# A change to a kernel

A Trainium2 kernel in Tile. Each change is traced through the code before it is run; then its result is given, and at the end why.

## The inputs

From the reference program:

~~~python
kernel_name = 'mk_adj_preln_d4_adj_256_f066d0'
~~~

The reference program's inputs, by name, type and shape:

~~~text
x: float32 [128, 64, 256]
adj: float32 [64, 64]
L0_gnn_Wg0: float32 [256, 256]
L0_gnn_bg0: float32 [256]
L0_gnn_Wg1: float32 [256, 256]
L0_gnn_bg1: float32 [256]
L0_gnn_Wih: float32 [4, 1024, 256]
L0_gnn_Whh: float32 [4, 1024, 256]
L0_gnn_bih: float32 [4, 1024]
L0_gnn_bhh: float32 [4, 1024]
L1_gnn_W1: float32 [512, 256]
L1_gnn_b1: float32 [512]
L1_gnn_g1: float32 [512]
L1_gnn_be1: float32 [512]
L1_gnn_W2: float32 [256, 512]
L1_gnn_b2: float32 [256]
L1_gnn_g2: float32 [256]
L1_gnn_be2: float32 [256]
L2_gnn_W: float32 [3, 256, 256]
L2_gnn_bias: float32 [256]
L3_gnn_Wqkv: float32 [256, 768]
L3_gnn_Wo: float32 [256, 256]
~~~

## The kernel

This version passes the check below. Parts that the changes do not touch are left out, as marked.

~~~python
from contextlib import ExitStack
import concourse.bass as bass
import concourse.tile as tile
from concourse import mybir
from concourse.bass import ts
from concourse.masks import make_identity
from concourse._compat import with_exitstack
F32 = mybir.dt.float32
AF = mybir.ActivationFunctionType
ALU = mybir.AluOpType
AX = mybir.AxisListType
P = 128
EPS = 1e-5
NEG = -1e30
@with_exitstack
def kernel_body(ctx: ExitStack, tc: tile.TileContext, a: dict, out: bass.AP):
    nc = tc.nc
    x = a["x"]
    B, T, D = x.shape
    NT = B * T
    KC = D // P
    SUP = 512
    NS = NT // SUP
    Q = SUP // P
    GRP = 2048
    NG = NT // GRP
    GB = GRP // T
    SG = GRP // SUP
    H1 = a["W1T"].shape[1]
    HC = H1 // P
    NL = a["WihT"].shape[0]
    G4 = a["WihT"].shape[2]
    NM = G4 // P
    assert T == 64 and D == 256 and NT % GRP == 0
    def rows(t):
        return t.rearrange("b t d -> (b t) d").rearrange("(s q p) d -> s p q d", p=P, q=Q)
    x_r, out_r = rows(x), rows(out)
    ctx.enter_context(tc.manual_schedule())
    const = ctx.enter_context(tc.tile_pool(name="const", bufs=1))
    psum = ctx.enter_context(tc.tile_pool(name="psum", bufs=8, space=bass.MemoryType.PSUM))
    lns = ctx.enter_context(tc.tile_pool(name="lns", bufs=3))
    dram = ctx.enter_context(tc.tile_pool(name="dram", bufs=1, space=bass.MemoryType.DRAM))
    hpool = ctx.enter_context(tc.tile_pool(name="hpool", bufs=1))
    lstm = ExitStack()
    lwb = lstm.enter_context(tc.tile_pool(name="lwb", bufs=1))
    def other_end(name, bufs):
        scope = ExitStack()
        return scope, scope.enter_context(tc.tile_pool(name=name, bufs=bufs, side="right"))
# ... lines 49 to 51 left out
    def bank():
        return psum.tile([P, 512], F32, tag="ps", name="ps")
    def load_const(name, src, shape, pool=const, queue=nc.sync):
        t = pool.tile(shape, F32, tag=name, name=name)
        queue.dma_start(t, src)
        return t
    def row_bcast(name, src, n, pool=const, queue=nc.sync):
        return load_const(name, bass.AP(tensor=src.tensor, offset=src.offset, ap=[[0, P], [1, n]]),
                          [P, n], pool, queue)
    def weight(name, src, pool=const, queue=nc.sync):
        k, m = src.shape
        return load_const(name, src.rearrange("(c p) m -> p c m", p=P), [P, k // P, m], pool, queue)
    ident = const.tile([P, P], F32, tag="ident", name="ident")
    make_identity(nc, ident)
    ones = first.tile([P, P], F32, tag="ones", name="ones")
    nc.gpsimd.memset(ones, 1.0)
    mhalf = const.tile([P, 8], F32, tag="mhalf", name="mhalf")
    nc.gpsimd.memset(mhalf, -0.5)
    def block_diag(name, src):
        t = first.tile([P, P], F32, tag=name, name=name)
        nc.vector.memset(t, 0.0)
        for r in range(0, P, T):
            nc.scalar.dma_start(t[r : r + T, r : r + T], src)
        return t
# ... lines 76 to 79 left out
    warm = const.tile([P, 1], F32, tag="warm", name="warm")
    nc.scalar.activation(warm, mhalf[:, 0:1], AF.Relu)
    con = {}
    def more_constants():
        con["wg1"] = weight("wg1", a["Wg1"], first)
        con["bg1"] = load_const("bg1", a["bg1"], [P, KC], first)
        con["bih"] = load_const("bih", a["bih"], [P, NL, NM])
        con["bhh"] = load_const("bhh", a["bhh"], [P, NL, NM])
        con["bn1"] = load_const("bn1", a["bn1"], [P, 3, HC])
        con["bn2"] = load_const("bn2", a["bn2"], [P, 3, KC])
        con["w1"] = weight("w1", a["W1T"])
    lbias = const.tile([P, NL, NM], F32, tag="lbias", name="lbias")
    rs_col = const.tile([P, 1], F32, tag="rs_col", name="rs_col")
    rsb = first.tile([P, D], F32, tag="rsb", name="rsb")
    rs_row = first.tile([P, P], F32, tag="rs_row", name="rs_row")
    ahT = const.tile([P, P], F32, tag="ahT", name="ahT")
    deg = const.tile([P, 4], F32, tag="deg", name="deg")
    adj3 = const.tile([P, 3, P], F32, tag="adj3", name="adj3")
    smask = const.tile([P, P], F32, tag="smask", name="smask")
    def row_sums():
        nc.vector.reduce_sum(rs_col, adj_bd, axis=AX.X)
        nc.vector.tensor_scalar_mul(rsb, bg0, rs_col)
        ps = bank()
        nc.tensor.matmul(ps[:, :P], ones, adjT_bd, start=True, stop=True)
        nc.vector.tensor_copy(rs_row, ps[:, :P])
    def adjacencies():
        nc.vector.tensor_add(lbias, con["bih"], con["bhh"])
        scr = first.tile([P, P], F32, tag="scr", name="scr")
# ... lines 108 to 116 left out
        dd = first.tile([P, P], F32, tag="dd", name="dd")
# ... lines 118 to 123 left out
        nc.gpsimd.affine_select(smask, adj_bd, pattern=[[-1, P]], base=0, channel_multiplier=1,
                                compare_op=ALU.is_ge, fill=NEG)
        nc.vector.memset(smask[T:P, 0:T], NEG)
        return dd
    def normalize(dd):
        ps = bank()
        nc.tensor.matmul(ps[:, :P], ones, dd, start=True, stop=True)
        nc.vector.scalar_tensor_tensor(ahT, ahT, deg[:, 3:4], ps[:, :P], op0=ALU.mult, op1=ALU.mult)
    def bcast_q(t):
        return t[:, None, :].to_broadcast([P, Q, t.shape[1]])
    def norm_of(pool, src):
        st = pool.tile([P, Q, 6], F32, tag="ln_st", name="ln_st")
        mv = pool.tile([P, Q, 2], F32, tag="ln_mv", name="ln_mv")
        rn = pool.tile([P, 2, Q], F32, tag="ln_rn", name="ln_rn")
        for q in range(Q):
            nc.vector.bn_stats(st[:, q, :], src[:, q, :])
            nc.vector.bn_aggr(mv[:, q, :], st[:, q, :])
        nc.vector.tensor_scalar_add(rn[:, 0, :], mv[:, :, 1], EPS)
        nc.gpsimd.tensor_tensor(rn[:, 0, :], rn[:, 0, :], mhalf[:, :Q], ALU.pow)
        nc.vector.scalar_tensor_tensor(rn[:, 1, :], mv[:, :, 0], -1.0, rn[:, 0, :],
                                       op0=ALU.mult, op1=ALU.mult)
        return rn
    def normalize_relu(h, src, rn):
        for q in range(Q):
            nc.scalar.activation(h[:, q, :], src[:, q, :], AF.Relu,
                                 bias=rn[:, 1, q : q + 1], scale=rn[:, 0, q : q + 1])
    def layernorm_relu(pool, src, tag="ln_h", bufs=None):
        rn = norm_of(pool, src)
        h = pool.tile([P, Q, D], F32, tag=tag, name=tag, bufs=bufs)
        normalize_relu(h, src, rn)
        return h
    def aggregate(pool, h, mT, tag, bufs=None):
        g = pool.tile([P, KC, SUP], F32, tag=tag, name=tag, bufs=bufs)
        for c in range(KC):
            p_ = bank()
            for q in range(Q):
                nc.tensor.matmul(p_[:, ts(q, P)], h[:, q, ts(c, P)], mT, start=True, stop=True)
            nc.vector.tensor_copy(g[:, c, :], p_)
        return g
    def to_token_major(src, add, dst):
        for q2 in range(0, Q, 2):
            p_ = bank().rearrange("p (q d) -> p q d", q=2)
            for q in range(2):
                for c in range(KC):
                    nc.tensor.transpose(p_[:, q, ts(c, P)], src(c, q2 + q), ident)
            nc.vector.tensor_add(dst[:, q2 : q2 + 2, :], add[:, q2 : q2 + 2, :], p_)
    hT = [(hpool if g < NG - 1 else hlast).tile([P, KC, GRP], F32, tag=f"hT{g}", name=f"hT{g}")
          for g in range(NG)]
    def place(s):
        return hbuf[s // SG], (s % SG) * SUP
    def graphs(s, c):
        v = hT[s // SG][:, c, :].rearrange("p (t b) -> p b t", b=GB)
        b = (s % SG) * (SUP // T)
        return v[:, b : b + SUP // T, :]
    def pipelined(gens, skew, live=()):
        gens, live, r = list(gens), list(live), 0
        while gens or live:
            if gens and r % skew == 0:
                live.insert(0, gens.pop(0))
            live = [g for g in live if next(g, "end") != "end"]
            r += 1
    A11, A12, A21, A22, S1, S2, S4 = range(7)
    S3 = A21
    OF = (None, A11, A12, S4, A22, S1, S2, S3)
    def load_lstm(src, tag, pool):
        w = pool.tile([P, 7, 4, P], F32, tag=tag, name=tag)
        v = src.rearrange("(c p) (g h m) -> h c p g m", p=P, g=4, m=P)
        for h in range(2):
            for c in range(2):
                nc.sync.dma_start(w[:, 2 * h + c], v[h, c])
        return w
    def weight_sums(w):
        g = nc.gpsimd
        g.tensor_add(w[:, S1], w[:, A21], w[:, A22])
        g.tensor_sub(w[:, S2], w[:, S1], w[:, A11])
        g.tensor_sub(w[:, S3], w[:, A11], w[:, A21])
        g.tensor_sub(w[:, S4], w[:, A12], w[:, S2])
    GATES = (("i", 0, AF.Sigmoid), ("g", 2, AF.Tanh), ("f", 1, AF.Sigmoid), ("o", 3, AF.Sigmoid))
    with tc.tile_pool(name="pa", bufs=2) as pa, tc.tile_pool(name="pax", bufs=3) as pax:
        def graph_part(s):
            xt = pax.tile([P, Q, D], F32, tag="xt", name="xt")
# ... lines 205 to 223 left out
            h1 = pa.tile([P, Q, D], F32, tag="h1", name="h1")
# ... lines 225 to 236 left out
            for o in range(KC):
# ... lines 238 to 241 left out
                t = pa.tile([P, SUP], F32, tag="h2", name="h2")
# ... lines 243 to 250 left out
    x1d = [dram.tile([P, Q, D], F32, tag=f"x1d{s}", name=f"x1d{s}") for s in range(NS)]
    pb, front, early = [], ExitStack(), [None] * 3
    def zslot(s, c):
        g, c0 = place(s)
        return g[:, c, c0 : c0 + SUP] if c < KC else zb[s][:, c - KC, :]
    def yslot(s, o):
        n, c = {(0, 0): (0, 0), (1, 1): (0, 1), (1, 0): (1, 1), (0, 1): (1, 0)}[s % 2, o]
        return zslot(s - s % 2 + n, c)
    def first_product(s):
        xt = pb[0].tile([P, Q, D], F32, tag="xt", name="xt")
# ... lines 261 to 263 left out
        hs = pb[0].tile([P, KC * SUP], F32, tag="hs", name="hs")
# ... lines 265 to 270 left out
        rn = norm_of(lns, xt)
# ... lines 272 to 276 left out
        ag = aggregate(pb[0], h, ahT, "ag", 2)
# ... lines 278 to 290 left out
    lg = lstm.enter_context(tc.tile_pool(name="lg", bufs=1))
    lh1 = lstm.enter_context(tc.tile_pool(name="lh1", bufs=1))
    even_state = ExitStack()
    lh0 = even_state.enter_context(tc.tile_pool(name="lh0", bufs=1))
    events = []
    def at(t, fn, *args):
        events.append((t, len(events), fn, args))
    def wide(v):
        return v.rearrange("p (w b) -> p w b", b=GB)
    def cols(blk, c, p, j):
        g, w0, n = blk
        v = hT[g][:, c, :].rearrange("p (t b) -> p t b", b=GB)
        return v[:, w0 * p + j : (w0 + n - 1) * p + j + 1 : p, :]
    def pairs_of(p):
        nw = T // p
        per = 512 // GB
        nblk = -(-nw // per)
        cut = [i * nw // nblk for i in range(nblk + 1)]
        parts = [(w0, w1 - w0) for w0, w1 in zip(cut, cut[1:])]
        if nblk % 2 == 0 and nw % nblk == 0:
            return [[(g, *w) for w in parts[k : k + 2]] for g in range(NG)
                    for k in range(0, nblk, 2)]
        return [[(g + d, *w) for d in range(2)] for g in range(0, NG, 2) for w in parts]
    def input_sums(st, j):
        b = [[cols(blk, c, st["p"], j) for c in range(KC)] for blk in st["blk"]]
        t = st["tx"] = []
        for k in range(4):
            t.append(wide(lg.tile([P, 512], F32, tag=f"tx{k}", name="tx")[:, : st["N"]]))
            yield nc.vector.tensor_sub(t[k], *((b[1][0], b[0][0]), (b[1][1], t[0]),
                                               (b[1][1], b[1][0]), (b[0][1], t[1 % len(t)]))[k])
    def state(st, n, h_of_o, last, j):
        o, tanh_c = (r["G"] for r in h_of_o)
        if last:
            for c in range(KC):
                nc.vector.tensor_mul(cols(st["blk"][n], c, st["p"], j),
                                     wide(o[:, n, c, : st["N"]]), wide(tanh_c[:, n, c, : st["N"]]))
            return
        if n == 0:
            st["h"] = st["pool"].tile([P, 2, KC, 512], F32, tag="h", name="h")
        nc.vector.tensor_mul(st["h"][:, n, :, : st["N"]], o[:, n, :, : st["N"]],
                             tanh_c[:, n, :, : st["N"]])
    def state_sums(st, engine):
        N = st["N"]
        t = st["th"] = st["pool"].tile([P, 3, 512], F32, tag="th", name="th")
        h = st["h"][:, :, :, :N]
        yield engine.tensor_sub(t[:, 0, :N], h[:, 1, 0], h[:, 0, 0])
        yield engine.tensor_sub(t[:, 1, :N], h[:, 1, 1], t[:, 0, :N])
        yield engine.tensor_sub(h[:, 1, 0], h[:, 1, 1], h[:, 1, 0])
        yield engine.tensor_sub(t[:, 2, :N], h[:, 0, 1], t[:, 1, :N])
    def gate(t0, st, j, l, w, gi, fn):
        N = st["N"]
# ... lines 342 to 358 left out
        def slot(n, hc):
            return r["G"][:, n, hc, :N]
        def new():
            r["G"] = lg.tile([P, 2, KC, 512], F32, tag="gate", name="gate", bufs=5)
        def act(n, hc, bank_=None):
            m = gi * KC + hc
            to = r["G"][:, :, hc, :N] if n is None else slot(n, hc)
            nc.scalar.activation(to, r[bank_][:, :N] if bank_ else to, fn,
                                 bias=lbias[:, l, m : m + 1])
        def add(n, hc, bank_):
            nc.vector.tensor_add(slot(n, hc), slot(n, hc), r[bank_][:, :N])
        def copy(op, n, hc, bank_):
            op(slot(n, hc), r[bank_][:, :N])
        at(t0 - 0.01, new)
# ... lines 373 to 382 left out
        at(t0 + 13.2, act, None, 0)
        at(t0 + 14.2, act, 0, 1, "a")
        return r, t0 + 15
    def both(fn, st, *tiles):
        def one(n):
            fn(*((t["G"] if isinstance(t, dict) and "G" in t else st["c"])[:, n, :, : st["N"]]
                 for t in tiles))
        return one
    def tanh_of(o_, c):
        nc.scalar.activation(o_, c, AF.Tanh)
    def step(t0, st, j, last, l, w, short_next):
        p = st["p"]
        u = 1 / 1.72 if j else 1 / 0.86
        sums = input_sums(st, j)
        for k in (-0.7, 0.1, 6.3, 7.1):
            at(t0 + k, next, sums)
        g, end, t = {}, {}, t0
        for name, gi, fn in GATES:
            if j or name != "f":
                g[name], end[name] = gate(t, st, j, l, w, gi, fn)
                t += 7
        if j == 0:
            def new_cell():
                st["c"] = st["pool"].tile([P, 2, KC, 512], F32, tag="cell", name="cell")
            e = end["g"]
            at(e - 0.01, new_cell)
            for n in range(2):
                at(e + 0.1 * n, both(nc.gpsimd.tensor_mul, st, "c", g["i"], g["g"]), n)
            squash, g["t"] = both(tanh_of, st, g["g"], "c"), g["g"]
            ready = e + 3.5 * u, e + 6.0 * u
            h_at = t + 13.3
        else:
            mul = both(nc.gpsimd.tensor_mul, st, g["g"], g["i"], g["g"])
            keep = both(nc.gpsimd.tensor_mul, st, "c", g["f"], "c")
            plus = both(nc.gpsimd.tensor_add, st, "c", "c", g["g"])
            keep_, plus_ = keep, plus
            e, when, h_at = end["f"], (0, 6 * u, 11 * u), t + 8.6
            if short_next:
                keep_ = both(nc.vector.tensor_mul, st, "c", g["f"], "c")
                plus_ = both(nc.vector.tensor_add, st, "c", "c", g["g"])
                when, h_at = (0.4, 11.0, 12.0), t + 14.3
            for n in range(2):
                at(end["g"] + 0.1 * n, mul, n)
                at(e + when[0] * n, (keep, keep_)[n], n)
                at(e + when[0] * n + 0.1, (plus, plus_)[n], n)
            squash, g["t"] = both(tanh_of, st, g["f"], "c"), g["f"]
            ready = e + when[1], e + when[2]
        for n in range(2):
            at(ready[n], squash, n)
            at(h_at + 0.8 * n, state, st, n, (g["o"], g["t"]), last, j)
        if not last:
            sums = state_sums(st, nc.vector if j else nc.gpsimd)
            for k in range(4):
                at(h_at + 1.6 + k * 0.8, next, sums)
        return t
    wt = {l: ([], []) for l in range(NL)}
    def load(l, which):
        src, tag = (a["WihT"], "wih") if which == 0 else (a["WhhT"], "whh")
        wt[l][which].append(load_lstm(src[l], tag, lwb if which or l % 2 else lwa))
    t = 0.0
    wt[0][0].append(wih0[0])
    for p in range(1, NL + 1):
        l = p - 1
        if p < NL:
            at(t + 7.5, load, l + 1, 0)
            at(t + (40 if p == 1 else 64), lambda l=l: weight_sums(wt[l + 1][0][0]))
        if p > 1:
            at(t + 7.5, load, l, 1)
        whh_due = p > 1
        pairs = pairs_of(p)
        for k in range(0, len(pairs), 2):
            sts = [{"blk": blk, "N": blk[0][2] * GB, "p": p, "pool": pool}
                   for blk, pool in zip(pairs[k : k + 2], (lh0, lh1))]
            for j in range(p):
                for st in sts:
                    if j and whh_due:
                        whh_due = False
                        at(t - 6, lambda l=l: weight_sums(wt[l][1][0]))
                    turn = j == p - 1 and 1 < p < NL and k + 2 >= len(pairs)
                    t = step(t, st, j, j == p - 1, l, wt[l], turn)
    t -= 28
    def make_room():
        even_state.close()
        odd_weights.close()
        pb.append(front.enter_context(tc.tile_pool(name="pb", bufs=3, side="right",
                                                   reuse_waits="tile")))
    def begin(s):
        early[s] = first_product(s)
        next(early[s])
    at(t + 8.4, make_room)
    for s, times in enumerate(((10.5, 12.5, 16.5, 28.3), (11.5, 22.3, 26.2, 31), (13, 33, 36.5))):
        at(t + times[0], begin, s)
        for when in times[1:]:
            at(t + when, lambda s: next(early[s]), s)
    for _, _, fn, args in sorted(events, key=lambda e: e[:2]):
        fn(*args)
    lstm.close()
    def bn_coeffs(pool, co, stats, c0, c1, prm, name):
        n = c1 - c0
        mv = pool.tile([P, n, 2], F32, tag=f"{name}mv{c0}", name=f"{name}mv")
        for c in range(n):
            nc.vector.bn_aggr(mv[:, c, :], stats[:, c0 + c, :, :].rearrange("p s k -> p (s k)"))
        scale, shift, v = (co[:, k, c0:c1] for k in range(3))
        nc.vector.tensor_scalar_add(v, mv[:, :, 1], EPS)
        nc.gpsimd.tensor_tensor(v, v, mhalf[:, :n], ALU.pow)
        nc.vector.tensor_mul(scale, v, prm[:, 1, c0:c1])
        nc.vector.tensor_mul(shift, mv[:, :, 0], scale)
        nc.vector.tensor_sub(shift, prm[:, 2, c0:c1], shift)
    co1 = const.tile([P, 3, HC], F32, tag="co1", name="co1")
    co2 = const.tile([P, 3, KC], F32, tag="co2", name="co2")
    spare = ctx.enter_context(tc.tile_pool(name="spare", bufs=1, reuse_waits="tile"))
    hbuf = [spare.tile([P, KC, GRP], F32, tag="hS", name="hS"), *hT]
    with tc.tile_pool(name="pz", bufs=1, reuse_waits="tile") as pz:
        w2 = pz.tile([P, 7, 2, P], F32, tag="w2", name="w2")
        for o in range(2):
            for c in range(2):
                nc.sync.dma_start(w2[:, 2 * o + c], a["W2T"].rearrange(
                    "(k c p) (o m) -> o c p k m", c=2, p=P, m=P)[o, c])
        zb = [pz.tile([P, HC - KC, SUP], F32, tag=f"z{s}", name=f"z{s}") for s in range(NS)]
        st1 = pz.tile([P, HC, NS, 6], F32, tag="st1", name="st1")
        st2 = pz.tile([P, KC, NS, 6], F32, tag="st2", name="st2")
        gens = [*early, *(first_product(s) for s in range(3, NS))]
        next(gens[3])
        next(gens[0])
        pipelined(gens[4:], 1, gens[3::-1])
        front.close()
        last.close()
        late = ctx.enter_context(tc.tile_pool(name="late", bufs=1, side="right", reuse_waits="tile"))
        wl2 = [weight(f"wl2_{k}", a["W"][k], late) for k in range(3)]
        bl2 = row_bcast("bl2", a["bias"], D, late)
        wqk = late.tile([P, KC, D], F32, tag="wqk", name="wqk")
        wvo = late.tile([P, KC, D], F32, tag="wvo", name="wvo")
        wqkv = weight("wqkv", a["Wqkv"], late)
        wo = weight("wo", a["Wo"], late)
        events = []
        def second_product(i, tp):
            t0 = 7.0 * i
            tt, banks = {}, {}
            def z(n, c):
                return zslot(2 * i + n, c)
            def relu(n, c):
                if i == 0 and n == 1 and c % 2 == 0:
                    nc.vector.tensor_scalar(z(n, c), z(n, c), co1[:, 0, c : c + 1],
                                            co1[:, 1, c : c + 1], op0=ALU.mult, op1=ALU.add)
                    nc.vector.tensor_scalar_max(z(n, c), z(n, c), 0.0)
                else:
                    nc.scalar.activation(z(n, c), z(n, c), AF.Relu, bias=co1[:, 1, c : c + 1],
                                         scale=co1[:, 0, c : c + 1])
            def sums(name, k, engine):
                if name != "T3" and name not in tt:
                    tt[name] = tp.tile([P, 2, SUP], F32, tag=name, name=name)
                b11, b21, b12, b22 = (z(n, 2 * k + c) for n in range(2) for c in range(2))
                if name == "T1":
                    engine.tensor_sub(tt["T1"][:, k], b12, b11)
                elif name == "T2":
                    engine.tensor_sub(tt["T2"][:, k], b22, tt["T1"][:, k])
                elif name == "T3":
                    engine.tensor_sub(b12, b22, b12)
                else:
                    engine.tensor_sub(tt["T4"][:, k], b21, tt["T2"][:, k])
            def product(name, j, ks=(0, 1)):
                new = name not in banks
                if new:
                    banks[name] = bank()
                for k in ks:
                    x_ = (z(0, 2 * k), z(0, 2 * k + 1), z(1, 2 * k + 1),
                          *(tt[v][:, k] if v in tt else None for v in ("T4", "T1", "T2")),
                          z(1, 2 * k))[j - 1]
                    nc.tensor.matmul(banks[name], w2[:, OF[j], k, :], x_, start=(new and k == 0),
                                     stop=(k == 1), skip_group_check=True)
            def evict(to, o, name):
                nc.scalar.activation(to, banks[name], AF.Identity, bias=con["bn2"][:, 0, o : o + 1])
            def add(to, src, name):
                nc.vector.tensor_add(to, src, banks[name])
            def y(n, o):
                return yslot(2 * i + n, o)
            def stats(n, o):
                nc.vector.bn_stats(st2[:, o, 2 * i + n, :], y(n, o))
            def at(t, fn, *args):
                events.append((t0 + t, len(events), fn, args))
            for k, (n, c) in enumerate(((0, 1), (0, 0), (0, 3), (0, 2), (1, 0), (1, 2), (1, 1), (1, 3))):
                at((-6.3, -5.8, -5.3, -4.4, -3.9, -3.4, -2.4, -1.9)[k], relu, n, c)
            for k, engine in enumerate((nc.vector, nc.gpsimd if i else nc.vector)):
                for name, t in (("T1", -2.8), ("T2", 0.1), ("T3", 0.6), ("T4", 1.6)):
                    at(t, sums, name, k, engine)
            for t, name, j in ((0, "c", 2), (1, "a", 1), (3, "b", 5), (5, "a", 6), (9, "a", 7),
                               (11, "b", 3), (13, "a", 4)):
                if i == 0 and t < 2:
                    at(t, product, name, j, (0,))
                    at(t + 1.1, product, name, j, (1,))
                else:
                    at(t, product, name, j)
            at(2.2, lambda: evict(y(0, 0), 0, "a"))
            at(3.1, lambda: add(y(0, 0), y(0, 0), "c"))
            at(3.6, stats, 0, 0)
            at(4, lambda: evict(y(1, 1), 1, "b"))
            at(6, lambda: evict(tt["T2"][:, 0], 0, "a"))
            at(10, lambda: add(y(1, 1), y(1, 1), "a"))
            at(10.5, stats, 1, 1)
            at(12, lambda: add(y(1, 0), tt["T2"][:, 0], "b"))
            at(12.5, stats, 1, 0)
            at(14.2, lambda: evict(y(0, 1), 1, "a"))
            at(15, stats, 0, 1)
        with tc.tile_pool(name="tp", bufs=2, reuse_waits="tile") as tp:
            for i in range(NS // 2):
                second_product(i, tp)
            for _, _, fn, args in sorted(events, key=lambda e: e[:2]):
                fn(*args)
        bn_coeffs(lns, co2, st2, 0, KC, con["bn2"], "bn2")
        wT = late.tile([P, 3 * KC, D], F32, tag="wT", name="wT")
        for k in range(3):
            p_ = bank().rearrange("p (d c) -> p d c", d=KC)
            for d in range(KC):
                for c in range(KC):
                    nc.tensor.transpose(p_[:, d, ts(c, P)], wqkv[:, c, ts(k * KC + d, P)], ident)
            nc.scalar.copy(wT[:, k * KC : (k + 1) * KC, :], p_)
        def weight_product(left, right, to):
            p_ = bank().rearrange("p (c m) -> p c m", c=KC)
            for c in range(KC):
                for d in range(KC):
                    nc.tensor.matmul(p_[:, c, :], wT[:, left * KC + d, ts(c, P)], right[:, d, :],
                                     start=(d == 0), stop=(d == KC - 1))
            nc.scalar.copy(to, p_)
        weight_product(0, wT[:, KC : 2 * KC, :], wqk)
    with tc.tile_pool(name="pc", bufs=2, reuse_waits="tile") as pc, \
            tc.tile_pool(name="pc1", bufs=1, reuse_waits="tile") as pc1:
        def rest(s):
            x1 = pc.tile([P, Q, D], F32, tag="x1", name="x1")
            nc.sync.dma_start(x1, x1d[s])
            y = [yslot(s, c) for c in range(KC)]
            for c in range(KC):
                nc.vector.tensor_scalar(y[c], y[c], co2[:, 0, c : c + 1], co2[:, 1, c : c + 1],
                                        op0=ALU.mult, op1=ALU.add)
            yield
            x2 = pc.tile([P, Q, D], F32, tag="x2", name="x2")
            to_token_major(lambda c, q: y[c][:, ts(q, P)], x1, x2)
            if s == 0:
                weight_product(2, wo, wvo)
            h = layernorm_relu(pc, x2)
            nc.gpsimd.tensor_add(x2, x2, bcast_q(bl2))
            yield
            ag = pc1.tile([P, KC, 3, SUP], F32, tag="ag3", name="ag3")
            for c in range(KC):
                for q2 in range(0, Q, 2):
                    half = [bank()[:, : 6 * T].rearrange("p (q k n) -> p q k n", q=2, k=3)
                            for _ in range(2)]
                    for q in range(2):
                        for b in range(2):
                            r = slice(b * T, (b + 1) * T)
                            nc.tensor.matmul(half[b][:, q], h[r, q2 + q, ts(c, P)], adj3[r, :, r],
                                             start=True, stop=True)
                    for b in range(2):
                        copy = nc.vector.tensor_copy if b else nc.scalar.copy
                        to = ag[:, c, :, q2 * P : (q2 + 2) * P].rearrange("p k (q n) -> p q k n", q=2)
                        copy(to[:, :, :, b * T : (b + 1) * T], half[b])
            yield
            x3 = pc.tile([P, Q, D], F32, tag="x3", name="x3", bufs=4)
            for q2 in range(0, Q, 2):
                p_ = bank().rearrange("p (q d) -> p q d", q=2)
                for q in range(2):
                    for n in range(3 * KC):
                        c, k = divmod(n, 3)
                        nc.tensor.matmul(p_[:, q, :], ag[:, c, k, ts(q2 + q, P)], wl2[k][:, c, :],
                                         start=(n == 0), stop=(n == 3 * KC - 1))
                nc.vector.tensor_add(x3[:, q2 : q2 + 2, :], x2[:, q2 : q2 + 2, :], p_)
            h = layernorm_relu(pc, x3, "ln_h3")
            yield
            h3T = pc.tile([P, KC, SUP], F32, tag="h3T", name="h3T")
            for c in range(KC):
                p_ = bank()
                for q in range(Q):
                    nc.tensor.transpose(p_[:, ts(q, P)], h[:, q, ts(c, P)], ident)
                nc.vector.tensor_copy(h3T[:, c, :], p_)
            yield
            qk = pc1.tile([P, KC, SUP], F32, tag="qk", name="qk")
            for o in range(KC):
                p_ = bank()
                for c in range(KC):
                    nc.tensor.matmul(p_, wqk[:, c, ts(o, P)], h3T[:, c, :],
                                     start=(c == 0), stop=(c == KC - 1))
                nc.scalar.copy(qk[:, o, :], p_)
            hw = pc.tile([P, Q, D], F32, tag="hw", name="hw")
            for q2 in range(0, Q, 2):
                p_ = bank().rearrange("p (q d) -> p q d", q=2)
                for q in range(2):
                    for c in range(KC):
                        nc.tensor.matmul(p_[:, q, :], h3T[:, c, ts(q2 + q, P)], wvo[:, c, :],
                                         start=(c == 0), stop=(c == KC - 1))
                nc.scalar.copy(hw[:, q2 : q2 + 2, :], p_)
            yield
            p_ = bank()
            for q in range(Q):
                for c in range(KC):
                    nc.tensor.matmul(p_[:, ts(q, P)], qk[:, c, ts(q, P)], h3T[:, c, ts(q, P)],
                                     start=(c == 0), stop=(c == KC - 1))
            sc = pc1.tile([P, Q, P], F32, tag="sc", name="sc")
            nc.vector.scalar_tensor_tensor(sc, p_.rearrange("p (q n) -> p q n", q=Q), D ** -0.5,
                                           bcast_q(smask), op0=ALU.mult, op1=ALU.add)
            mx = pc.tile([P, 3, Q], F32, tag="mx", name="mx", bufs=3)
            nc.vector.tensor_reduce(mx[:, 0, :], sc, AX.X, ALU.max, negate=True)
            for q in range(Q):
                nc.scalar.activation(sc[:, q, :], sc[:, q, :], AF.Exp, bias=mx[:, 0, q : q + 1],
                                     accum_out=mx[:, 1, q : q + 1])
            yield
            p_ = bank()
            for q in range(Q):
                nc.tensor.transpose(p_[:, ts(q, P)], sc[:, q, :], ident)
            eT = pc1.tile([P, SUP], F32, tag="eT", name="eT")
            nc.vector.tensor_copy(eT, p_)
            nc.vector.reciprocal(mx[:, 2, :], mx[:, 1, :])
            yield
            for q2 in range(0, Q, 2):
                p_ = bank().rearrange("p (q d) -> p q d", q=2)
                for q in range(2):
                    nc.tensor.matmul(p_[:, q, :], eT[:, ts(q2 + q, P)], hw[:, q2 + q, :],
                                     start=True, stop=True)
                for q in range(2):
                    nc.vector.scalar_tensor_tensor(x3[:, q2 + q, :], p_[:, q, :],
                                                   mx[:, 2, q2 + q : q2 + q + 1],
                                                   x3[:, q2 + q, :], op0=ALU.mult, op1=ALU.add)
            nc.sync.dma_start(out_r[s], x3)
            yield
        pipelined(map(rest, range(NS)), 2)
def kernel(x, adj, L0_gnn_Wg0, L0_gnn_bg0, L0_gnn_Wg1, L0_gnn_bg1, L0_gnn_Wih, L0_gnn_Whh,
           L0_gnn_bih, L0_gnn_bhh, L1_gnn_W1, L1_gnn_b1, L1_gnn_g1, L1_gnn_be1, L1_gnn_W2,
           L1_gnn_b2, L1_gnn_g2, L1_gnn_be2, L2_gnn_W, L2_gnn_bias, L3_gnn_Wqkv, L3_gnn_Wo):
    import numpy as np
    import concourse.bacc as bacc
    from concourse.bass_utils import run_bass_kernel_spmd as run
    def cols(v):
        v = np.asarray(v)
        v = v.reshape(*v.shape[:-1], -1, P)
        return np.moveaxis(v, -1, 0)
    laid = {
        "x": x, "adj": adj, "adjT": np.asarray(adj).T,
        "Wg0": L0_gnn_Wg0, "bg0": L0_gnn_bg0, "Wg1": L0_gnn_Wg1, "bg1": cols(L0_gnn_bg1),
        "WihT": np.asarray(L0_gnn_Wih).transpose(0, 2, 1),
        "WhhT": np.asarray(L0_gnn_Whh).transpose(0, 2, 1),
        "bih": cols(L0_gnn_bih), "bhh": cols(L0_gnn_bhh),
        "W1T": np.asarray(L1_gnn_W1).T, "W2T": np.asarray(L1_gnn_W2).T,
        "bn1": cols(np.stack([L1_gnn_b1, L1_gnn_g1, L1_gnn_be1])),
        "bn2": cols(np.stack([L1_gnn_b2, L1_gnn_g2, L1_gnn_be2])),
        "W": L2_gnn_W, "bias": L2_gnn_bias, "Wqkv": L3_gnn_Wqkv, "Wo": L3_gnn_Wo,
    }
    nc = bacc.Bacc("TRN2", target_bir_lowering=False, num_devices=1)
    arrays, aps = {}, {}
    for name, v in laid.items():
        v = np.ascontiguousarray(v)
        arrays[f"in_{name}_dram"] = v
        aps[name] = nc.dram_tensor(f"in_{name}_dram", v.shape, mybir.dt.from_np(v.dtype),
                                   kind="ExternalInput").ap()
    out = nc.dram_tensor("out_dram", x.shape, F32, kind="ExternalOutput").ap()
    with tile.TileContext(nc) as tc:
        kernel_body(tc, aps, out)
    r = run(nc, [arrays], core_ids=[0])
    return r.results[0]["out_dram"]
~~~

## The check

Each version is built for the chip and then run in the instruction-level simulator with its race detector on. The run must end, and the outputs must be finite and agree with the reference within bounds. A version can fail by a data race, a semaphore race, a deadlock, NaN or inf, wrong values, a read of memory that it has not written, or a refusal by the build. The simulator fills memory that was never written with NaN and refuses most reads of bytes that still belong to an earlier tile. Tile gives a tile its slot at its first write; tiles of one tag take their slots in the order in which the code first writes them, while other ready work may be reordered; a deadlock over slots is found when the kernel is built. The race detector takes semaphore waits and drains, with what follows from them, as order. Queue order serves between TensorE's matmuls and transposes, except in the row-tile case below; on another engine it does not order a compute instruction's write after an earlier compute instruction's read, whatever the distance. It also counts as data races, when nothing orders them, two engines on one PSUM bank and 32-partition quadrant, reads included; two matmuls from different row tiles of one tiling mode into one bank and quadrant; and two Pool instructions in which different Q7 cores both read or both write the same 16 partitions, the cores being counted from each operand's start partition. A wait on an engine's compute instruction covers its earlier compute instructions. Most reads of SBUF or PSUM bytes last written under another tensor's name are refused, padding included.

## Change 1, to the kernel above

~~~diff
--- before.py
+++ after.py
@@ -511,6 +511,7 @@
         wl2 = [weight(f"wl2_{k}", a["W"][k], late) for k in range(3)]
         bl2 = row_bcast("bl2", a["bias"], D, late)
         wqk = late.tile([P, KC, D], F32, tag="wqk", name="wqk")
+        aqk = late.tile([P, 7, P], F32, tag="aqk", name="aqk")
         wvo = late.tile([P, KC, D], F32, tag="wvo", name="wvo")
         wqkv = weight("wqkv", a["Wqkv"], late)
         wo = weight("wo", a["Wo"], late)
@@ -604,105 +605,251 @@
                                      start=(d == 0), stop=(d == KC - 1))
             nc.scalar.copy(to, p_)
         weight_product(0, wT[:, KC : 2 * KC, :], wqk)
+        for o in range(2):
+            for c in range(2):
+                nc.gpsimd.tensor_copy(aqk[:, 2 * o + c, :], wqk[:, c, ts(o, P)])
+        weight_sums(aqk)
+    PERIOD, HALF = 52.5, SUP // 2
+    NP = NS // 2
     with tc.tile_pool(name="pc", bufs=2, reuse_waits="tile") as pc, \
             tc.tile_pool(name="pc1", bufs=1, reuse_waits="tile") as pc1:
-        def rest(s):
-            x1 = pc.tile([P, Q, D], F32, tag="x1", name="x1")
-            nc.sync.dma_start(x1, x1d[s])
+        events = []
+        def rest(s, at, only_pair, t_T, t_G, t_W, t_h, t_QH, t_S, t_soft, t_E, t_O, end):
+            first_, v = s == 0, {}
             y = [yslot(s, c) for c in range(KC)]
-            for c in range(KC):
+            def two(p_):
+                return p_.rearrange("p (q d) -> p q d", q=2)
+            def q2s(k):
+                return slice(2 * k, 2 * k + 2)
+            def load():
+                v["x1"] = pc.tile([P, Q, D], F32, tag="x1", name="x1")
+                nc.sync.dma_start(v["x1"], x1d[s])
+            def affine(c):
                 nc.vector.tensor_scalar(y[c], y[c], co2[:, 0, c : c + 1], co2[:, 1, c : c + 1],
                                         op0=ALU.mult, op1=ALU.add)
-            yield
-            x2 = pc.tile([P, Q, D], F32, tag="x2", name="x2")
-            to_token_major(lambda c, q: y[c][:, ts(q, P)], x1, x2)
-            if s == 0:
-                weight_product(2, wo, wvo)
-            h = layernorm_relu(pc, x2)
-            nc.gpsimd.tensor_add(x2, x2, bcast_q(bl2))
-            yield
-            ag = pc1.tile([P, KC, 3, SUP], F32, tag="ag3", name="ag3")
-            for c in range(KC):
-                for q2 in range(0, Q, 2):
-                    half = [bank()[:, : 6 * T].rearrange("p (q k n) -> p q k n", q=2, k=3)
-                            for _ in range(2)]
-                    for q in range(2):
-                        for b in range(2):
-                            r = slice(b * T, (b + 1) * T)
-                            nc.tensor.matmul(half[b][:, q], h[r, q2 + q, ts(c, P)], adj3[r, :, r],
-                                             start=True, stop=True)
+            def turn(k):
+                if k == 0:
+                    v["x2"] = pc.tile([P, Q, D], F32, tag="x2", name="x2")
+                v["T"] = two(bank())
+                for q in range(2):
+                    for c in range(KC):
+                        nc.tensor.transpose(v["T"][:, q, ts(c, P)], y[c][:, ts(2 * k + q, P)], ident)
+            def turned(k):
+                nc.vector.tensor_add(v["x2"][:, q2s(k)], v["x1"][:, q2s(k)], v["T"])
+            def norm(src, tag, halves, t_rows, t_relu):
+                def new():
+                    v["st"] = pc.tile([P, Q, 6], F32, tag="ln_st", name="ln_st", bufs=4)
+                    v["mv"] = pc.tile([P, Q, 2], F32, tag="ln_mv", name="ln_mv", bufs=4)
+                    v["rn"] = pc.tile([P, 2, Q], F32, tag="ln_rn", name="ln_rn", bufs=4)
+                    v[tag] = pc.tile([P, Q, D], F32, tag=tag, name=tag)
+                def stats(q):
+                    nc.vector.bn_stats(v["st"][:, q, :], v[src][:, q, :])
+                    nc.vector.bn_aggr(v["mv"][:, q, :], v["st"][:, q, :])
+                def root(qs):
+                    rn = v["rn"][:, 0, qs]
+                    nc.vector.tensor_scalar_add(rn, v["mv"][:, qs, 1], EPS)
+                    nc.gpsimd.tensor_tensor(rn, rn, mhalf[:, : qs.stop - qs.start], ALU.pow)
+                def shift(qs):
+                    nc.vector.scalar_tensor_tensor(v["rn"][:, 1, qs], v["mv"][:, qs, 0], -1.0,
+                                                   v["rn"][:, 0, qs], op0=ALU.mult, op1=ALU.mult)
+                def relu(q):
+                    nc.scalar.activation(v[tag][:, q, :], v[src][:, q, :], AF.Relu,
+                                         bias=v["rn"][:, 1, q : q + 1], scale=v["rn"][:, 0, q : q + 1])
+                at(t_rows[0] - 0.01, new)
+                for q in range(Q):
+                    at(t_rows[q // 2] + 0.6 * (q % 2), stats, q)
+                for k, qs in enumerate((q2s(0), q2s(1)) if halves else (slice(0, Q),)):
+                    at(t_relu[k] - 1.5, root, qs)
+                    at(t_relu[k] - 0.1, shift, qs)
+                    for q in range(qs.start, qs.stop):
+                        at(t_relu[k] + 0.6 * (q - qs.start), relu, q)
+            def biased():
+                nc.gpsimd.tensor_add(v["x2"], v["x2"], bcast_q(bl2))
+            def graphs3(c, k):
+                if "ag" not in v:
+                    v["ag"] = pc.tile([P, KC, 3, SUP], F32, tag="ag3", name="ag3")
+                half = [bank()[:, : 6 * T].rearrange("p (q k n) -> p q k n", q=2, k=3)
+                        for _ in range(2)]
+                for q in range(2):
                     for b in range(2):
-                        copy = nc.vector.tensor_copy if b else nc.scalar.copy
-                        to = ag[:, c, :, q2 * P : (q2 + 2) * P].rearrange("p k (q n) -> p q k n", q=2)
-                        copy(to[:, :, :, b * T : (b + 1) * T], half[b])
-            yield
-            x3 = pc.tile([P, Q, D], F32, tag="x3", name="x3", bufs=4)
-            for q2 in range(0, Q, 2):
-                p_ = bank().rearrange("p (q d) -> p q d", q=2)
+                        r = slice(b * T, (b + 1) * T)
+                        nc.tensor.matmul(half[b][:, q], v["h2"][r, 2 * k + q, ts(c, P)], adj3[r, :, r],
+                                         start=True, stop=True)
+                for b in range(2):
+                    copy = nc.vector.tensor_copy if b else nc.scalar.copy
+                    to = v["ag"][:, c, :, 2 * k * P : (2 * k + 2) * P]
+                    copy(to.rearrange("p k (q n) -> p q k n", q=2)[:, :, :, b * T : (b + 1) * T], half[b])
+            def weigh(k):
+                p_ = v["W"] = two(bank())
                 for q in range(2):
                     for n in range(3 * KC):
-                        c, k = divmod(n, 3)
-                        nc.tensor.matmul(p_[:, q, :], ag[:, c, k, ts(q2 + q, P)], wl2[k][:, c, :],
-                                         start=(n == 0), stop=(n == 3 * KC - 1))
-                nc.vector.tensor_add(x3[:, q2 : q2 + 2, :], x2[:, q2 : q2 + 2, :], p_)
-            h = layernorm_relu(pc, x3, "ln_h3")
-            yield
-            h3T = pc.tile([P, KC, SUP], F32, tag="h3T", name="h3T")
-            for c in range(KC):
+                        c, m = divmod(n, 3)
+                        nc.tensor.matmul(p_[:, q, :], v["ag"][:, c, m, ts(2 * k + q, P)],
+                                         wl2[m][:, c, :], start=(n == 0), stop=(n == 3 * KC - 1))
+            def weighed(k):
+                if k == 0:
+                    v["x3"] = pc.tile([P, Q, D], F32, tag="x3", name="x3", bufs=4)
+                nc.vector.tensor_add(v["x3"][:, q2s(k)], v["x2"][:, q2s(k)], v["W"])
+            def h3(c):
+                if c == 0:
+                    v["h3T"] = pc.tile([P, KC, SUP], F32, tag="h3T", name="h3T")
                 p_ = bank()
                 for q in range(Q):
-                    nc.tensor.transpose(p_[:, ts(q, P)], h[:, q, ts(c, P)], ident)
-                nc.vector.tensor_copy(h3T[:, c, :], p_)
-            yield
-            qk = pc1.tile([P, KC, SUP], F32, tag="qk", name="qk")
-            for o in range(KC):
+                    nc.tensor.transpose(p_[:, ts(q, P)], v["h3"][:, q, ts(c, P)], ident)
+                v["h", c] = p_
+            def h3_copy(c):
+                nc.vector.tensor_copy(v["h3T"][:, c, :], v["h", c])
+            def b_(c, n):
+                return v["h3T"][:, c, ts(n, HALF)]
+            def qsum(k):
+                if k == 1:
+                    v["t"] = pc1.tile([P, 5, HALF], F32, tag="tq", name="tq")
+                t = v["t"]
+                nc.vector.tensor_sub(t[:, k], *(None, (b_(0, 1), b_(0, 0)), (b_(1, 1), t[:, 1]),
+                                                (b_(1, 1), b_(0, 1)), (b_(1, 0), t[:, 2]))[k])
+            def c_(o, n):
+                return v["qk"][:, o, ts(n, HALF)]
+            def qproduct(name, j):
+                new = ("q", name) not in v
+                if new:
+                    v["q", name] = bank()[:, :HALF]
+                if "qk" not in v:
+                    v["qk"] = pc1.tile([P, KC, SUP], F32, tag="qk", name="qk")
+                x_ = (b_(0, 0), b_(1, 0), b_(1, 1), *(v["t"][:, k] for k in (4, 1, 2, 3)))[j - 1]
+                nc.tensor.matmul(v["q", name], aqk[:, OF[j], :], x_, start=new,
+                                 stop=(name, j) in (("a", 4), ("b", 3), ("c", 2)), skip_group_check=True)
+            def qcopy(o, n, name):
+                nc.scalar.copy(c_(o, n), v["q", name])
+            def qadd(o, n, name):
+                nc.vector.tensor_add(c_(o, n), c_(o, n), v["q", name])
+            def qdirect(o):
+                if o == 0:
+                    v["qk"] = pc1.tile([P, KC, SUP], F32, tag="qk", name="qk")
                 p_ = bank()
                 for c in range(KC):
-                    nc.tensor.matmul(p_, wqk[:, c, ts(o, P)], h3T[:, c, :],
+                    nc.tensor.matmul(p_, wqk[:, c, ts(o, P)], v["h3T"][:, c, :],
                                      start=(c == 0), stop=(c == KC - 1))
-                nc.scalar.copy(qk[:, o, :], p_)
-            hw = pc.tile([P, Q, D], F32, tag="hw", name="hw")
-            for q2 in range(0, Q, 2):
-                p_ = bank().rearrange("p (q d) -> p q d", q=2)
+                nc.scalar.copy(v["qk"][:, o, :], p_)
+            def hv(q):
+                if q == 0:
+                    v["hw"] = pc.tile([P, Q, D], F32, tag="hw", name="hw")
+                if q % 2 == 0:
+                    v["H"] = two(bank())
+                for c in range(KC):
+                    nc.tensor.matmul(v["H"][:, q % 2, :], v["h3T"][:, c, ts(q, P)], wvo[:, c, :],
+                                     start=(c == 0), stop=(c == KC - 1))
+            def hv_copy(k):
+                nc.scalar.copy(v["hw"][:, q2s(k)], v["H"])
+            def scores():
+                v["S"] = bank()
+                for q in range(Q):
+                    for c in range(KC):
+                        nc.tensor.matmul(v["S"][:, ts(q, P)], v["qk"][:, c, ts(q, P)],
+                                         v["h3T"][:, c, ts(q, P)], start=(c == 0), stop=(c == KC - 1))
+            def masked():
+                v["sc"] = pc1.tile([P, Q, P], F32, tag="sc", name="sc")
+                nc.vector.scalar_tensor_tensor(v["sc"], v["S"].rearrange("p (q n) -> p q n", q=Q),
+                                               D ** -0.5, bcast_q(smask), op0=ALU.mult, op1=ALU.add)
+            def largest():
+                v["mx"] = pc.tile([P, 3, Q], F32, tag="mx", name="mx")
+                nc.vector.tensor_reduce(v["mx"][:, 0, :], v["sc"], AX.X, ALU.max, negate=True)
+            def exps(q):
+                nc.scalar.activation(v["sc"][:, q, :], v["sc"][:, q, :], AF.Exp,
+                                     bias=v["mx"][:, 0, q : q + 1], accum_out=v["mx"][:, 1, q : q + 1])
+            def turn_e(qs):
+                if qs.start == 0:
+                    v["eT"] = pc1.tile([P, SUP], F32, tag="eT", name="eT")
+                v["E"] = bank()
+                for q in range(qs.start, qs.stop):
+                    nc.tensor.transpose(v["E"][:, ts(q, P)], v["sc"][:, q, :], ident)
+            def turned_e(qs):
+                c = slice(qs.start * P, qs.stop * P)
+                nc.vector.tensor_copy(v["eT"][:, c], v["E"][:, c])
+                nc.vector.reciprocal(v["mx"][:, 2, qs], v["mx"][:, 1, qs])
+            def attend(k):
+                v["O", k] = two(bank())
                 for q in range(2):
-                    for c in range(KC):
-                        nc.tensor.matmul(p_[:, q, :], h3T[:, c, ts(q2 + q, P)], wvo[:, c, :],
-                                         start=(c == 0), stop=(c == KC - 1))
-                nc.scalar.copy(hw[:, q2 : q2 + 2, :], p_)
-            yield
-            p_ = bank()
+                    nc.tensor.matmul(v["O", k][:, q, :], v["eT"][:, ts(2 * k + q, P)],
+                                     v["hw"][:, 2 * k + q, :], start=True, stop=True)
+            def attended(k):
+                for q in range(2 * k, 2 * k + 2):
+                    nc.vector.scalar_tensor_tensor(v["x3"][:, q, :], v["O", k][:, q % 2, :],
+                                                   v["mx"][:, 2, q : q + 1], v["x3"][:, q, :],
+                                                   op0=ALU.mult, op1=ALU.add)
+                if end:
+                    nc.sync.dma_start(out_r[s, :, q2s(k)], v["x3"][:, q2s(k)])
+                elif k:
+                    nc.sync.dma_start(out_r[s], v["x3"])
+            at(t_T - 8, load)
+            for c in range(KC):
+                at(t_T - 2 + 0.6 * c, affine, c)
+            for k in range(2):
+                at(t_T + 0.45 * k, turn, k)
+                at(t_T + 0.45 * k + 0.01, turned, k)
+            if first_:
+                norm("x2", "h2", True, (t_T + 0.455, t_T + 2.6), (t_T + 2.5, t_T + 4.6))
+                at(t_T + 7, biased)
+            else:
+                norm("x2", "h2", False, (t_T + 1.5, t_T + 2.8), (t_T + 6,))
+                at(t_T + 9, biased)
+            for k in range(4):
+                at(t_G + 0.8 * k, graphs3, *((k % 2, k // 2) if first_ else (k // 2, k % 2)))
+            for k in range(2):
+                at(t_W[k], weigh, k)
+                at(t_W[k] + 5.3, weighed, k)
+            norm("x3", "h3", False, (t_W[0] + 5.8, t_W[1] + 5.8), (t_W[1] + 8.8,))
+            for c in range(KC):
+                at(t_h + 0.45 * c, h3, c)
+                at(t_h + 0.45 * (c + 1), h3_copy, c)
+            if not end:
+                for k in range(1, 5):
+                    at(t_h + 1.1 + 0.35 * k, qsum, k)
+                u = 0.43
+                for k, (name, j) in ((0, ("c", 2)), (1, ("a", 1)), (4, ("b", 5)), (5, ("a", 6)),
+                                     (8, ("b", 3)), (9, ("a", 7)), (13, ("a", 4))):
+                    at(t_QH + k * u, qproduct, name, j)
+                for q, k in enumerate((2, 6, 10, 14)):
+                    at(t_QH + k * u, hv, q)
+                at(t_QH + 2 * u, qcopy, 0, 0, "a")
+                at(t_QH + 3 * u, qadd, 0, 0, "c")
+                at(t_QH + 5.1 * u, qcopy, 1, 1, "b")
+                at(t_QH + 6.1 * u, qcopy, 0, 1, "a")
+                at(t_QH + 8 * u, hv_copy, 0)
+                at(t_QH + 10.1 * u, qadd, 1, 1, "a")
+                at(t_QH + 10.2 * u, qadd, 0, 1, "b")
+                at(t_QH + 14.1 * u, qcopy, 1, 0, "a")
+                at(t_QH + 16 * u, hv_copy, 1)
+            else:
+                for o in range(KC):
+                    at(t_QH[0] + 1.7 * o, qdirect, o)
+                for q in range(Q):
+                    at(t_QH[1 + q], hv, q)
+                for k in range(2):
+                    at(t_QH[2 + 2 * k] + 0.9, hv_copy, k)
+            at(t_S, scores)
+            at(t_S + 2, masked)
+            at(t_soft, largest)
             for q in range(Q):
-                for c in range(KC):
-                    nc.tensor.matmul(p_[:, ts(q, P)], qk[:, c, ts(q, P)], h3T[:, c, ts(q, P)],
-                                     start=(c == 0), stop=(c == KC - 1))
-            sc = pc1.tile([P, Q, P], F32, tag="sc", name="sc")
-            nc.vector.scalar_tensor_tensor(sc, p_.rearrange("p (q n) -> p q n", q=Q), D ** -0.5,
-                                           bcast_q(smask), op0=ALU.mult, op1=ALU.add)
-            mx = pc.tile([P, 3, Q], F32, tag="mx", name="mx", bufs=3)
-            nc.vector.tensor_reduce(mx[:, 0, :], sc, AX.X, ALU.max, negate=True)
-            for q in range(Q):
-                nc.scalar.activation(sc[:, q, :], sc[:, q, :], AF.Exp, bias=mx[:, 0, q : q + 1],
-                                     accum_out=mx[:, 1, q : q + 1])
-            yield
-            p_ = bank()
-            for q in range(Q):
-                nc.tensor.transpose(p_[:, ts(q, P)], sc[:, q, :], ident)
-            eT = pc1.tile([P, SUP], F32, tag="eT", name="eT")
-            nc.vector.tensor_copy(eT, p_)
-            nc.vector.reciprocal(mx[:, 2, :], mx[:, 1, :])
-            yield
-            for q2 in range(0, Q, 2):
-                p_ = bank().rearrange("p (q d) -> p q d", q=2)
-                for q in range(2):
-                    nc.tensor.matmul(p_[:, q, :], eT[:, ts(q2 + q, P)], hw[:, q2 + q, :],
-                                     start=True, stop=True)
-                for q in range(2):
-                    nc.vector.scalar_tensor_tensor(x3[:, q2 + q, :], p_[:, q, :],
-                                                   mx[:, 2, q2 + q : q2 + q + 1],
-                                                   x3[:, q2 + q, :], op0=ALU.mult, op1=ALU.add)
-            nc.sync.dma_start(out_r[s], x3)
-            yield
-        pipelined(map(rest, range(NS)), 2)
+                at(t_soft + 0.7 + 0.6 * q, exps, q)
+            for k, qs in enumerate((q2s(0), q2s(1)) if end else (slice(0, Q),)):
+                at(t_E + 0.2 * k, turn_e, qs)
+                at(t_E + 0.2 * k + 0.1, turned_e, qs)
+            for k in range(2):
+                at(t_O + 0.86 * k, attend, k)
+                at(t_O + 0.86 * k + 0.9, attended, k)
+        for i in range(NP):
+            t0, first_, end = PERIOD * i, i == 0, i == NP - 1
+            def at(t, fn, *args, t0=t0):
+                events.append((t0 + t, len(events), fn, args))
+            rest(2 * i, at, i, -8.6 if first_ else -27.8, 0, (7.0, 12.6), 25.6, 32.6, 40.0, 42.7,
+                 49.6 if end else 46.5, 51.5 if end else 48.85, False)
+            if first_:
+                at(-7.6, weight_product, 2, wo, wvo)
+            rest(2 * i + 1, at, i, -3.0 if first_ else -20.6, 12.3 if first_ else 3.5, (19.5, 26.5), 39.1,
+                 (42.0, 45.4, 48.3, 49.1, 50.3) if end else 42.0, 46.3 if end else 50.6,
+                 49.0 if end else 59.5, 53.4 if end else 64.7, 54.4 if end else 70.3, end)
+        for _, _, fn, args in sorted(events, key=lambda e: e[:2]):
+            fn(*args)
 def kernel(x, adj, L0_gnn_Wg0, L0_gnn_bg0, L0_gnn_Wg1, L0_gnn_bg1, L0_gnn_Wih, L0_gnn_Whh,
            L0_gnn_bih, L0_gnn_bhh, L1_gnn_W1, L1_gnn_b1, L1_gnn_g1, L1_gnn_be1, L1_gnn_W2,
            L1_gnn_b2, L1_gnn_g2, L1_gnn_be2, L2_gnn_W, L2_gnn_bias, L3_gnn_Wqkv, L3_gnn_Wo):
~~~

### Trace

1. Hunks in order.
   - Pool `late`: new tile `aqk` `[P, 7, P]`, 3584 bytes per partition.
   - After `weight_product(0, ...)`: four GpSimd copies of `wqk` blocks into `aqk`, then `weight_sums(aqk)`. `PERIOD`, `HALF` and `NP` are set.
   - `rest` changes from a generator to timed events over tags x1, x2, ln_st/ln_mv/ln_rn (in `pc`, now bufs=4), h2, h3, ag3 (now in `pc`, two slots), x3, h3T, tq (new), qk, hw, sc, mx (now two), eT, and the PSUM tag `ps`.
   - The qk product becomes a seven-product scheme on half-width banks, except where `end` holds.
   - The driver adds two `rest` calls per pair, sorts the events by time and calls them. Call order is therefore the order in which reads and writes are traced.

2. `aqk`. Copies fill indices 2*o+c = 0..3 before `weight_sums` writes S1=4, S2=5, S3=2, S4=6. S1 reads A21 before S3 overwrites it. All operands are fp32 SBUF on GpSimd, so they are legal. Each matmul index in `OF` (0,1,6,3,4,5,2) is written. Cross-instruction order comes from Tile's tracked dependencies. Closed.

3. Does the seven-product algebra hold? t1 = B12-B11, t2 = B22-t1, t3 = B22-B12, t4 = B21-t2.
   - Bank c holds P2. Bank a holds P1, then +P6, +P7, +P4. Bank b holds P5, then +P3.
   - In units of u: copy a at 2 and add c at 3 give C11 = P1+P2.
   - Copy b at 5.1 gives C22 = P5; add a at 10.1 (P1+P6+P7) completes it.
   - Copy a at 6.1 gives C12 = P1+P6; add b at 10.2 (P5+P3) completes it.
   - Copy a at 14.1, after P4 at 13, gives C21 = P1+P6+P7+P4.
   
   The values are right. The reads between the accumulating matmuls here, all issued with `skip_group_check=True`, are allowed once synchronised: the Trainium skill (PSUM page) permits a synchronised read of a partial sum on hardware and says `last_mm` has no effect. Only the first write of each bank has `start`, and each name owns its bank. Closed.

4. Events of `norm` for s=0. The call is `norm("x2", "h2", True, (t_T + 0.455, t_T + 2.6), (t_T + 2.5, t_T + 4.6))` with t_T = -8.6.
   - `turn`/`turned` for k=0 fall at t_T+0 and +0.01; for k=1 at +0.45 and +0.46.
   - `new` is at +0.445.
   - `at(t_rows[q // 2] + 0.6 * (q % 2), stats, q)` gives q=0 at +0.455, q=1 at +1.055, q=2 at +2.6, q=3 at +3.2.
   - `at(t_relu[k] - 1.5, root, qs)` gives k=0 at +1.0 and k=1 at +3.1.
   
   Question: does root run after the statistics of both its rows? In absolute times root(0:2) is called at -7.6 and stats(1) at -7.545. root(2:4) is at -5.5 and stats(3) at -5.4.
   
   Sorting is on the time first, so root comes first both times. `nc.vector.tensor_scalar_add(rn, v["mv"][:, qs, 1], EPS)` with qs = 0:2 reads mv[:, 0, 1] and mv[:, 1, 1]. Only `bn_aggr` for q=0 has been traced. mv[:, 1, :] has no writer yet in this tile, which is the first of tag ln_mv in `pc`. Tile can form no read-after-write edge to a write that comes later; it sees a write after the read and orders it that way. The bytes are never written, or still belong to an earlier tile such as one of `pz`. The question stays open as a failure.

5. Could another line fill mv? `new` only calls `pc.tile`, and no memset of mv exists. The old `norm_of` ran all four `bn_aggr` calls before the add. For s>0, stats end at t_T+3.4 and root is at t_T+4.5. For h3, stats(3) is at t_W[1]+6.4 and root at +7.3. Only s=0's h2 norm is affected, twice.

6. Transposed and weighted banks. `v["W"]` is overwritten by weigh(1): 7.0+5.3 = 12.3 is before 12.6, and 19.5+5.3 = 24.8 is before 26.5. `v["T"]` is consumed 0.01 after each turn. Both are sound.

7. `v["H"]` in the non-end branch: hv at 2u, 6u, 10u, 14u, copies at 8u and 16u. Sound. In the end branch t_QH = (42.0, 45.4, 48.3, 49.1, 50.3), so hv(0..3) falls at 45.4, 48.3, 49.1, 50.3 and hv_copy(0) at 48.3+0.9 = 49.2. hv(2) at 49.1 has already run `v["H"] = two(bank())`. hv_copy(0) then reads the new bank, whose half for q=3 is written only at 50.3. This is a second read of bytes without a writer in that tile, and rows 0 and 1 of hw would also be wrong. It lies in the last pair, much later than step 4.

8. Slots, as a deadlock would show at build time.
   - x2 (two): s1 ends at 26.5+5.3 = 31.8, s3 starts at 52.5-20.6 = 31.9; s2 ends at 70.4, s4 starts at 77.2. Fits.
   - ag3 (two): s0 0..12.6, s1 12.3..26.5, s2 from 52.5. Fits.
   - h3T (two): s0 25.6..40, s1 39.1..50.6, s2 from 78.1. Fits.
   - qk (one): 32.6..40, then 42..50.6. tq (one): to 38.2, then from 40.55. Fits.
   - hw, mx, eT: s0's eT is read until 49.71 and s1's is written at 64.8; in the last pair until 52.36, then 53.5. Fits.
   - sc (one): in ordinary pairs 42..46.5, then 52.6. In the last pair the odd `masked` is at 46.3+2 = 48.3 while the even `turn_e` reads sc at 49.6.

9. Is that last sc case a cycle? Vector would stall at `masked` until TensorE finishes the even transposes. TensorE's work before them is hv(1) and hv(2), which needs h3T, wvo and a free bank. Even `exps` on ScalarE end at 45.2. None of these waits on a Vector instruction after `masked`. Banks live then are the odd S and at most two H banks, well below 8. No cycle across engines exists; a builder that insisted on one global order would refuse it, which the printed lines do not settle.

10. Space: ag3 gains 12 KiB with its second slot, tq 5 KiB, aqk 3.5 KiB. The total cannot be formed from the printed lines. The new operands are legal: GpSimd touches only SBUF and matmul outputs stay within one bank.

11. Weighing. The read of mv[:, 1, 1] in root(0:2) of s=0 precedes its only writer on every schedule, and is the first fault the run meets. The same pattern follows 2.1 units later, and hv_copy(0) in the last pair is a third case. The sc overlap is only a possible build refusal, since no engine cycle closes. The forecast is that the simulator will stop at a read of bytes not written in that tile.

Verdict before the run: it reads memory that it has not written, or goes out of bounds (chance of passing: 4 in 100).

### Result

The version read memory that it had not written, or went out of bounds.

~~~text
RuntimeError: Attempt to read data for sbuf tensor ln_mv_6818 (id: 685) accessed memory that's potentially conflicting with
  - z2_5348 (line 501, id: 549)
~~~

## Trying a fix

Step 4 found it: `ln_mv_6818` (id 685) is the `mv` that `root` reads before `stats(1)`; its bytes last belonged to `z2_5348` (id 549, line 501), a `pz` tile. `root` must follow both statistics. Step 7's early-replaced bank and step 9's `sc` overlap are mended too.

~~~diff
--- before.py
+++ after.py
@@ -660,5 +660,5 @@
                     at(t_rows[q // 2] + 0.6 * (q % 2), stats, q)
                 for k, qs in enumerate((q2s(0), q2s(1)) if halves else (slice(0, Q),)):
-                    at(t_relu[k] - 1.5, root, qs)
+                    at(t_relu[k] - 1.3, root, qs)
                     at(t_relu[k] - 0.1, shift, qs)
                     for q in range(qs.start, qs.stop):
@@ -826,5 +826,5 @@
                     at(t_QH[1 + q], hv, q)
                 for k in range(2):
-                    at(t_QH[2 + 2 * k] + 0.9, hv_copy, k)
+                    at(t_QH[2 + 2 * k] + 0.7, hv_copy, k)
             at(t_S, scores)
             at(t_S + 2, masked)
@@ -843,5 +843,5 @@
                 events.append((t0 + t, len(events), fn, args))
             rest(2 * i, at, i, -8.6 if first_ else -27.8, 0, (7.0, 12.6), 25.6, 32.6, 40.0, 42.7,
-                 49.6 if end else 46.5, 51.5 if end else 48.85, False)
+                 48.2 if end else 46.5, 51.5 if end else 48.85, False)
             if first_:
                 at(-7.6, weight_product, 2, wo, wvo)
~~~

For s=0, `root` now falls at t_T+1.2 and t_T+3.3, after statistics at 1.055 and 3.2, and before `shift`. `hv_copy(0)` falls at 49.0, before `hv(2)` at 49.1. The even `turn_e` at 48.2 precedes the odd `masked` at 48.3, so `sc` lifetimes no longer overlap. No tile grows. Later stages have not run yet; a pass is likelier than not. Chance of passing: 85 in 100.

The patched version passed the check.

The run confirms the patch as a whole; it was not run on a chip. Both `root` reads and `hv_copy(0)` now follow their writers, so it cures the fault. No run tested the three hunks singly. The third is a precaution: step 9 finds no cycle, and the even `turn_e` now comes before the odd `masked` and `hv(1)`, both at 48.3. It gives up that planned order, which no run showed to be faulty.

## Why change 1 failed

The rule that decides the case is the check's: most reads of bytes that still belong to an earlier tile are refused, and this is one of them. Tile orders a read after the writes already traced, and sorted event times fix that order. Before the change, `norm_of` called all four `bn_aggr` before the add.

Step 7's fault has another rule: `v["H"]` is looked up when `hv_copy` is called, so a later bank under that entry is what gets read.

By the code, a chip would give wrong values: stale bytes would become the variance that scales the rows `q` 1 and 3 of `s=0` (not run).

The trace in hindsight. The forecast was right. Step 4 decided it, and step 5 confined the pattern to s=0's h2 norm. Step 4's "such as one of `pz`" is confirmed. Step 7's second fault was not reached in the failing run; the patched version does not have it. Step 9's doubt whether the build would refuse the `sc` overlap is settled: the failing version was built, and stopped in the simulator on the read. The patched version no longer has the overlap. Step 10's open space total fits, since the patched version changes no tile's size.

To carry over. When a generator is turned into timed events, compute for each consumer the latest time of all its producers, including per-row offsets such as `0.6 * (q % 2)`, and see that the consumer sorts after it. Also check that no shared entry such as `v["H"]` is rebound before its reader is called.
